# Start-up and steady-state reordering in the hand-synchronised DLRM tower: constant-load semaphores, weight splitting, one-hot prefetch and PE order

A Trainium2 kernel in raw Bass, reviewed for correctness before it was run.

## The reference

~~~python
import numpy as np
import jax
import jax.numpy as jnp
def _softmax(x, axis=-1):
    return jax.nn.softmax(x, axis=axis)
def _gelu(x):
    return jax.nn.gelu(x, approximate=True)
def _silu(x):
    return jax.nn.silu(x)
def _sigmoid(x):
    return jax.nn.sigmoid(x)
def _layernorm(x, axis=-1, eps=1e-05):
    m = jnp.mean(x, axis=axis, keepdims=True)
    v = jnp.var(x, axis=axis, keepdims=True)
    return (x - m) / jnp.sqrt(v + eps)
def _scatter_add(tgt, idx, src, axis=0):
    return tgt.at[idx].add(src)
def _segment_sum(src, seg, n):
    return jax.ops.segment_sum(src, seg, n)
kernel_name = 'mk_dlrm_tower_d1_rec_r8_887ed9'
def setup_inputs(seed: int=0):
    np.random.seed(seed)
    _w = jnp.asarray
    def _rec_inputs():
        import jax
        import jax.numpy as jnp
        _tk = jax.random.key(seed)
        ids = jnp.stack([jax.random.randint(jax.random.fold_in(_tk, 200 + f), (2048,), 0, v, jnp.int32) for f, v in enumerate([1250, 125000, 12500, 1000, 12500, 12500, 12500, 1000, 1250, 1000, 1000, 1000, 12500, 1000, 1250, 1000, 12500, 1000, 12500, 12500, 1250, 1000, 1000, 12500, 1000, 1000])], axis=1)
        tbl_0 = 0.05 * jax.random.normal(jax.random.fold_in(_tk, 500 + 0), (1250, 128), jnp.float32)
        tbl_1 = 0.05 * jax.random.normal(jax.random.fold_in(_tk, 500 + 1), (125000, 128), jnp.float32)
        tbl_2 = 0.05 * jax.random.normal(jax.random.fold_in(_tk, 500 + 2), (12500, 128), jnp.float32)
        tbl_3 = 0.05 * jax.random.normal(jax.random.fold_in(_tk, 500 + 3), (1000, 128), jnp.float32)
        tbl_4 = 0.05 * jax.random.normal(jax.random.fold_in(_tk, 500 + 4), (12500, 128), jnp.float32)
        tbl_5 = 0.05 * jax.random.normal(jax.random.fold_in(_tk, 500 + 5), (12500, 128), jnp.float32)
        tbl_6 = 0.05 * jax.random.normal(jax.random.fold_in(_tk, 500 + 6), (12500, 128), jnp.float32)
        tbl_7 = 0.05 * jax.random.normal(jax.random.fold_in(_tk, 500 + 7), (1000, 128), jnp.float32)
        tbl_8 = 0.05 * jax.random.normal(jax.random.fold_in(_tk, 500 + 8), (1250, 128), jnp.float32)
        tbl_9 = 0.05 * jax.random.normal(jax.random.fold_in(_tk, 500 + 9), (1000, 128), jnp.float32)
        tbl_10 = 0.05 * jax.random.normal(jax.random.fold_in(_tk, 500 + 10), (1000, 128), jnp.float32)
        tbl_11 = 0.05 * jax.random.normal(jax.random.fold_in(_tk, 500 + 11), (1000, 128), jnp.float32)
        tbl_12 = 0.05 * jax.random.normal(jax.random.fold_in(_tk, 500 + 12), (12500, 128), jnp.float32)
        tbl_13 = 0.05 * jax.random.normal(jax.random.fold_in(_tk, 500 + 13), (1000, 128), jnp.float32)
        tbl_14 = 0.05 * jax.random.normal(jax.random.fold_in(_tk, 500 + 14), (1250, 128), jnp.float32)
        tbl_15 = 0.05 * jax.random.normal(jax.random.fold_in(_tk, 500 + 15), (1000, 128), jnp.float32)
        tbl_16 = 0.05 * jax.random.normal(jax.random.fold_in(_tk, 500 + 16), (12500, 128), jnp.float32)
        tbl_17 = 0.05 * jax.random.normal(jax.random.fold_in(_tk, 500 + 17), (1000, 128), jnp.float32)
        tbl_18 = 0.05 * jax.random.normal(jax.random.fold_in(_tk, 500 + 18), (12500, 128), jnp.float32)
        tbl_19 = 0.05 * jax.random.normal(jax.random.fold_in(_tk, 500 + 19), (12500, 128), jnp.float32)
        tbl_20 = 0.05 * jax.random.normal(jax.random.fold_in(_tk, 500 + 20), (1250, 128), jnp.float32)
        tbl_21 = 0.05 * jax.random.normal(jax.random.fold_in(_tk, 500 + 21), (1000, 128), jnp.float32)
        tbl_22 = 0.05 * jax.random.normal(jax.random.fold_in(_tk, 500 + 22), (1000, 128), jnp.float32)
        tbl_23 = 0.05 * jax.random.normal(jax.random.fold_in(_tk, 500 + 23), (12500, 128), jnp.float32)
        tbl_24 = 0.05 * jax.random.normal(jax.random.fold_in(_tk, 500 + 24), (1000, 128), jnp.float32)
        tbl_25 = 0.05 * jax.random.normal(jax.random.fold_in(_tk, 500 + 25), (1000, 128), jnp.float32)
        _rk = jax.random.fold_in(_tk, 7)
        r_dense_features = -0.000520686 + 1.00062 * jax.random.normal(jax.random.fold_in(_rk, 101), (2048, 128), jnp.float32)
        W_top1 = 0.0405887 * jax.random.normal(jax.random.fold_in(_tk, 801), (607, 512), jnp.float32)
        W_top2 = 0.0441942 * jax.random.normal(jax.random.fold_in(_tk, 802), (512, 256), jnp.float32)
        W_top3 = 0.0625 * jax.random.normal(jax.random.fold_in(_tk, 803), (256, 1), jnp.float32)
        b_top1 = jnp.zeros((512,), jnp.float32)
        b_top2 = jnp.zeros((256,), jnp.float32)
        return (r_dense_features, ids, tbl_0, tbl_1, tbl_2, tbl_3, tbl_4, tbl_5, tbl_6, tbl_7, tbl_8, tbl_9, tbl_10, tbl_11, tbl_12, tbl_13, tbl_14, tbl_15, tbl_16, tbl_17, tbl_18, tbl_19, tbl_20, tbl_21, tbl_22, tbl_23, tbl_24, tbl_25, W_top1, b_top1, W_top2, b_top2, W_top3)
    r_dense_features, ids, tbl_0, tbl_1, tbl_2, tbl_3, tbl_4, tbl_5, tbl_6, tbl_7, tbl_8, tbl_9, tbl_10, tbl_11, tbl_12, tbl_13, tbl_14, tbl_15, tbl_16, tbl_17, tbl_18, tbl_19, tbl_20, tbl_21, tbl_22, tbl_23, tbl_24, tbl_25, W_top1, b_top1, W_top2, b_top2, W_top3 = _rec_inputs()
    def _L0_rec_setup():
        import jax, jax.numpy as jnp
        import numpy as np
        NUM_SPARSE = 26
        EMBED_DIM = 128
        BATCH = 2048
        key = jax.random.key(seed)
        k1, k2 = jax.random.split(key)
        dense_features = jax.random.normal(k1, (BATCH, EMBED_DIM), dtype=jnp.float32)
        sparse_features = jax.random.normal(k2, (BATCH, NUM_SPARSE, EMBED_DIM), dtype=jnp.float32)
        return {'dense_features': dense_features, 'sparse_features': sparse_features}
    _L0_rec_all = _L0_rec_setup()
    _L0_rec_in = {k: v for k, v in _L0_rec_all.items() if k in ()}
    del _L0_rec_all
    return {'r_dense_features': r_dense_features, 'ids': ids, 'tbl_0': tbl_0, 'tbl_1': tbl_1, 'tbl_2': tbl_2, 'tbl_3': tbl_3, 'tbl_4': tbl_4, 'tbl_5': tbl_5, 'tbl_6': tbl_6, 'tbl_7': tbl_7, 'tbl_8': tbl_8, 'tbl_9': tbl_9, 'tbl_10': tbl_10, 'tbl_11': tbl_11, 'tbl_12': tbl_12, 'tbl_13': tbl_13, 'tbl_14': tbl_14, 'tbl_15': tbl_15, 'tbl_16': tbl_16, 'tbl_17': tbl_17, 'tbl_18': tbl_18, 'tbl_19': tbl_19, 'tbl_20': tbl_20, 'tbl_21': tbl_21, 'tbl_22': tbl_22, 'tbl_23': tbl_23, 'tbl_24': tbl_24, 'tbl_25': tbl_25, 'W_top1': W_top1, 'b_top1': b_top1, 'W_top2': W_top2, 'b_top2': b_top2, 'W_top3': W_top3}
def reference(r_dense_features, ids, tbl_0, tbl_1, tbl_2, tbl_3, tbl_4, tbl_5, tbl_6, tbl_7, tbl_8, tbl_9, tbl_10, tbl_11, tbl_12, tbl_13, tbl_14, tbl_15, tbl_16, tbl_17, tbl_18, tbl_19, tbl_20, tbl_21, tbl_22, tbl_23, tbl_24, tbl_25, W_top1, b_top1, W_top2, b_top2, W_top3):
    import jax
    import jax.numpy as jnp
    def _L0_rec_ref(dense_features, sparse_features):
        import jax, jax.numpy as jnp
        import numpy as np
        NUM_SPARSE = 26
        EMBED_DIM = 128
        BATCH = 2048
        F = NUM_SPARSE + 1
        combined = jnp.concatenate([dense_features[:, None, :], sparse_features], axis=1)
        interactions = jnp.einsum('bfd,bgd->bfg', combined, combined)
        iu, ju = jnp.triu_indices(F, k=1)
        interactions_flat = interactions[:, iu, ju]
        return jnp.concatenate([dense_features, interactions_flat], axis=1)
    e = jnp.stack([tbl_0[ids[:, 0]], tbl_1[ids[:, 1]], tbl_2[ids[:, 2]], tbl_3[ids[:, 3]], tbl_4[ids[:, 4]], tbl_5[ids[:, 5]], tbl_6[ids[:, 6]], tbl_7[ids[:, 7]], tbl_8[ids[:, 8]], tbl_9[ids[:, 9]], tbl_10[ids[:, 10]], tbl_11[ids[:, 11]], tbl_12[ids[:, 12]], tbl_13[ids[:, 13]], tbl_14[ids[:, 14]], tbl_15[ids[:, 15]], tbl_16[ids[:, 16]], tbl_17[ids[:, 17]], tbl_18[ids[:, 18]], tbl_19[ids[:, 19]], tbl_20[ids[:, 20]], tbl_21[ids[:, 21]], tbl_22[ids[:, 22]], tbl_23[ids[:, 23]], tbl_24[ids[:, 24]], tbl_25[ids[:, 25]]], axis=1)
    z = _L0_rec_ref(r_dense_features, e)
    z = z.reshape(z.shape[0], -1)
    h = jnp.concatenate([z, r_dense_features], axis=1)
    h = jnp.maximum(h @ W_top1 + b_top1, 0.0)
    h = jnp.maximum(h @ W_top2 + b_top2, 0.0)
    y = h @ W_top3
    return y
_drawn_inputs = setup_inputs
def setup_inputs(seed=0):
    import zlib
    import numpy as np
    out = dict(_drawn_inputs(seed))
    spreads = {'b_top1': (0.0, 0.1), 'b_top2': (0.0, 0.1)}
    factors = {}
    for name, (base, spread) in spreads.items():
        noise = np.random.default_rng([zlib.crc32(name.encode()), seed]).standard_normal(out[name].shape)
        drawn = base * np.exp(spread * noise) if base else spread * noise
        out[name] = jnp.asarray(drawn.astype(out[name].dtype))
    for name, factor in factors.items():
        out[name] = (out[name] * factor).astype(out[name].dtype)
    return out
~~~

## The kernel before

This version passed the check below.

~~~python
from contextlib import ExitStack
import concourse.bass as bass
import numpy as np
from concourse import mybir
BATCH, FIELDS, DIM = 2048, 26, 128
FEATURES = FIELDS + 1
SMALL_ROWS = 1000
ONEHOT = [3, 7, 9, 10, 11, 13, 15, 17, 21]
GATHER = [f for f in range(FIELDS) if f not in ONEHOT]
SLOTS = [0] + [1 + f for f in GATHER] + [1 + f for f in ONEHOT]
HALF = 128
BLOCK = 2 * HALF
BLOCKS = BATCH // BLOCK
SHIFTS = FEATURES // 2
PAIR_F = 9
PAIR_CHUNKS = FEATURES // PAIR_F
PAIR_ROWS = PAIR_F * SHIFTS
N1, N2 = 512, 256
def build_tower(nc, dense_t, gather_ids, onehot_ids, tables, small_tables, row_numbers,
                identity, w1_pairs, w1_dense, b1, w2, b2, w3, out):
    f32, f32r, i32 = mybir.dt.float32, mybir.dt.float32r, mybir.dt.int32
    ALU, ACT = mybir.AluOpType, mybir.ActivationFunctionType
    NG, NO = len(GATHER), len(ONEHOT)
    GROUP = 4
    GROUPS = [(s, min(GROUP, NG - s)) for s in range(0, NG, GROUP)]
    NGR = len(GROUPS)
    TCHUNKS = 8
    TPART = SMALL_ROWS // TCHUNKS
    UNITS = [range(k, min(k + 2, NO)) for k in range(0, NO, 2)]
    NU = len(UNITS)
    QUADS, QROWS = 4, 32
    BANK_ROWS = QROWS // 2
    WRAP = FEATURES + SHIFTS
    TB = BLOCK // QUADS
    XCHUNKS = PAIR_CHUNKS + 1
    K1, K2 = N1 // 128, N2 // 128
    scratch = nc.dram_tensor("interaction_scratch", (FEATURES, WRAP, QUADS, TB), f32,
                             kind="Internal").ap()
    ctx = ExitStack()
    with ctx:
        def sb(name, shape, dt=f32):
            return ctx.enter_context(nc.sbuf_tensor(name, shape, dt))
        def sem(name):
            return ctx.enter_context(nc.semaphore(name))
        ident = sb("ident", [128, 128])
        rownum = sb("rownum", [TPART, TCHUNKS])
        idx = [sb(f"idx{h}", [128, NG], i32) for h in range(2)]
        oh_ids = sb("oh_ids", [TPART, NO, BLOCK], i32)
        rows = [sb(f"rows{h}", [128, NG, DIM]) for h in range(2)]
        EW = HALF * FEATURES
        emb = [sb(f"emb{h}", [128, EW + 32 - FEATURES]) for h in range(2)]
        tbl = [sb(f"tbl_{p}", [TPART, NO, TCHUNKS, DIM], f32r) for p in ("hi", "lo")]
        onehot = [sb(f"onehot{s}", [TPART, TCHUNKS, BLOCK], f32r) for s in range(2)]
        dense = sb("dense", [128, BLOCK])
        inter = sb("inter", [128, WRAP, TB])
        x = sb("x", [128, XCHUNKS, BLOCK])
        xr = [sb(f"x_{p}", [128, XCHUNKS, BLOCK], f32r) for p in ("hi", "lo")]
        w1r = [sb(f"w1_{p}", [128, XCHUNKS, N1], f32r) for p in ("hi", "lo")]
        w2r = [sb(f"w2_{p}", [128, K1, N2], f32r) for p in ("hi", "lo")]
        w3s = sb("w3s", [128, K2])
        b1s = sb("b1s", [128, K1])
        b2s = sb("b2s", [128, K2])
        h1 = sb("h1", [128, K1, BLOCK])
        h1r = [sb(f"h1_{p}", [128, K1, BLOCK], f32r) for p in ("hi", "lo")]
        h2 = sb("h2", [128, K2, BLOCK])
        stage = [t[:, :, :].rearrange("p c b -> p (c b)") for t in (x, h1)]
        ycol = sb("ycol", [128, 2 * BLOCKS])
        yrow = sb("yrow", [2 * BLOCKS, 128])
        def pb(name):
            return ctx.enter_context(nc.psum_tensor(name, [128, 512], f32))
        ps_t = [pb(f"ps_t{b}") for b in range(2)]
        ps_o = [pb(f"ps_o{b}") for b in range(2)]
        ps_g = [pb(f"ps_g{b}") for b in range(2)]
        ps_m = [pb(f"ps_m{b}") for b in range(2)]
        last_l1 = [p[:, 0:BLOCK] for p in (ps_m[0], ps_o[0], ps_o[1], ps_t[0])]
        last_l2 = [p[:, 0:BLOCK] for p in ps_g]
        consts_loaded = sem("consts_loaded")
        stage_loaded = [sem(f"stage_loaded{s}") for s in range(2)]
        idx_loaded = [sem(f"idx_loaded{h}") for h in range(2)]
        oh_ids_loaded = sem("oh_ids_loaded")
        dense_loaded = sem("dense_loaded")
        gathered = [[sem(f"gathered{h}_{g}") for g in range(NGR)] for h in range(2)]
        stage_split = sem("stage_split")
        onehot_ready = sem("onehot_ready")
        onehot_used = sem("onehot_used")
        onehot_placed = sem("onehot_placed")
        dense_placed = sem("dense_placed")
        transposed = sem("transposed")
        rows_placed = sem("rows_placed")
        gram_done = sem("gram_done")
        gram_copied = sem("gram_copied")
        inter_stored = sem("inter_stored")
        x_loaded = [sem(f"x_loaded{c}") for c in range(XCHUNKS)]
        stage_hi = sem("stage_hi")
        w1_dense_added = sem("w1_dense_added")
        x_hi = sem("x_hi")
        h1_hi = sem("h1_hi")
        x_split = sem("x_split")
        l1_done = sem("l1_done")
        h1_ready = sem("h1_ready")
        h1_split = sem("h1_split")
        l2_done = sem("l2_done")
        h2_ready = sem("h2_ready")
        l3_done = sem("l3_done")
        y_copied = sem("y_copied")
        y_turned = sem("y_turned")
        y_row = sem("y_row")
        pool_step, sp_step, dve_step = sem("pool_step"), sem("sp_step"), sem("dve_step")
        out_stored = sem("out_stored")
        def wait(eng, s, value):
            if not isinstance(value, int) or value > 0:
                eng.wait_ge(s, value)
        items = [(small_tables[k].rearrange("(p c) d -> p (c d)", c=TCHUNKS), TPART, TCHUNKS * DIM)
                 for k in range(NO)]
        items += [(w1_pairs[:, 0:2, :].rearrange("p c n -> p (c n)"), PAIR_ROWS, 2 * N1),
                  (w1_pairs[:, 2, :], PAIR_ROWS, N1),
                  (w1_dense.rearrange("p c n -> p (c n)"), 128, 2 * N1),
                  (w2.rearrange("p c n -> p (c n)"), 128, K1 * N2)]
        DENSE_ITEM = NO + 2
        def split_of(n):
            if n < NO:
                parts = [t[:, n, :, :].rearrange("p c d -> p (c d)") for t in tbl]
            elif n == NO:
                parts = [t[0:PAIR_ROWS, 0:2, :].rearrange("p c n -> p (c n)") for t in w1r]
            elif n == NO + 1:
                parts = [t[0:PAIR_ROWS, 2, :] for t in w1r]
            elif n == DENSE_ITEM:
                parts = [t[:, PAIR_CHUNKS, :] for t in w1r]
            else:
                parts = [t[:, :, :].rearrange("p c n -> p (c n)") for t in w2r]
            return (N1 if n in (NO + 1, DENSE_ITEM) else 1024, *parts)
        block = ctx.enter_context(nc.Block())
        @block.sync
        def _(sp):
            def load_idx(i, h):
                sp.dma_start(idx[h][:, :], gather_ids[2 * i + h]).then_inc(idx_loaded[h], 16)
            def load_oh_ids(i):
                src = onehot_ids[i]
                sp.dma_start(oh_ids[:, :, :].rearrange("p k b -> p (k b)"),
                             src.to_broadcast([TPART, NO * BLOCK])).then_inc(oh_ids_loaded, 16)
            def load_dense(i):
                sp.dma_start(dense[:, :], dense_t[i]).then_inc(dense_loaded, 16)
            def load_stage(n):
                src, r, w = items[n]
                if n >= 2:
                    sp.wait_ge(stage_split, n - 1)
                sp.dma_start(stage[n % 2][0:r, 0:w], src).then_inc(stage_loaded[n % 2], 16)
            def next_idx(i, h):
                sp.wait_ge(transposed, NGR * (2 * i + h + 1))
                sp.sem_inc(sp_step, 1)
                load_idx(i + 1, h)
            def next_dense(i):
                sp.wait_ge(dense_placed, 2 * (i + 1))
                sp.sem_inc(sp_step, 1)
                load_dense(i + 1)
            def next_oh_ids(i):
                sp.wait_ge(onehot_ready, NO * (i + 1))
                sp.sem_inc(sp_step, 1)
                load_oh_ids(i + 1)
            def next_block_loads(i):
                next_dense(i)
                next_idx(i, 0)
                next_oh_ids(i)
                next_idx(i, 1)
            def turn_interactions(i):
                wait(sp, x_split, XCHUNKS * i)
                sp.sem_inc(sp_step, 1)
                sp.dma_start(x[:, PAIR_CHUNKS, :], dense_t[i]).then_inc(x_loaded[PAIR_CHUNKS], 16)
                sp.wait_ge(gram_copied, 8 * (i + 1))
                sp.sem_inc(sp_step, 1)
                for j in range(QUADS):
                    sp.dma_start(scratch[:, :, j, :], inter[QROWS * j:QROWS * j + FEATURES, :, :]
                                 ).then_inc(inter_stored, 16)
                sp.wait_ge(inter_stored, 16 * QUADS * (i + 1))
                for c in range(PAIR_CHUNKS):
                    src = bass.AP(tensor=scratch.tensor,
                                  offset=(PAIR_F * c * (WRAP + 1) + 1) * BLOCK,
                                  ap=[[(WRAP + 1) * BLOCK, PAIR_F], [BLOCK, SHIFTS], [1, BLOCK]])
                    sp.dma_start(x[0:PAIR_ROWS, c, :], src).then_inc(x_loaded[c], 16)
            load_idx(0, 0)
            load_idx(0, 1)
            sp.dma_start(rownum[:, :], row_numbers).then_inc(consts_loaded, 16)
            load_oh_ids(0)
            load_stage(0)
            load_stage(1)
            load_dense(0)
            for dst, src in ((ident, identity), (w3s, w3), (b1s, b1), (b2s, b2)):
                sp.dma_start(dst[:, :], src).then_inc(consts_loaded, 16)
            for n in range(2, len(items)):
                if n == NO:
                    next_dense(0)
                    next_idx(0, 0)
                if n == NO + 1:
                    next_oh_ids(0)
                load_stage(n)
            next_idx(0, 1)
            sp.wait_ge(stage_split, len(items))
            turn_interactions(0)
            with sp.Fori(1, BLOCKS - 1) as i:
                next_block_loads(i)
                turn_interactions(i)
            turn_interactions(BLOCKS - 1)
            sp.wait_ge(y_row, 1)
            sp.dma_start(out, yrow[:, :]).then_inc(out_stored, 16)
            sp.wait_ge(out_stored, 16)
        @block.gpsimd
        def _(pool):
            def gather_half(i, h):
                pool.wait_ge(idx_loaded[h], 16 * (i + 1))
                for g, (s, n) in enumerate(GROUPS):
                    wait(pool, transposed, 2 * NGR * (i - 1) + NGR * h + g + 1)
                    pool.sem_inc(pool_step, 1)
                    for k in range(s, s + n):
                        pool.indirect_dma_start(
                            rows[h][:, k, :], None, tables[k],
                            bass.IndirectOffsetOnAxis(ap=idx[h][:, k:k + 1], axis=0),
                        ).then_inc(gathered[h][g], 16)
            gather_half(0, 0)
            gather_half(0, 1)
            with pool.Fori(1, BLOCKS) as i:
                gather_half(i, 0)
                gather_half(i, 1)
        @block.tensor
        def _(pe):
            def onehot_lookups(i, fields):
                for k in fields:
                    u = k // 2
                    if isinstance(i, int) and i == 0:
                        pe.wait_ge(stage_split, k + 1)
                    pe.wait_ge(onehot_ready, NO * i + k + 1)
                    if k % 2 == 0:
                        wait(pe, onehot_placed, 2 * (NU * i + (u - 1 if u else 0)))
                    o = ps_o[u % 2][:, BLOCK * (k % 2):BLOCK * (k % 2 + 1)]
                    for c in range(TCHUNKS):
                        for p in range(2):
                            mm = pe.matmul(o, tbl[p][:, k, c, :], onehot[k % 2][:, c, :],
                                           start=(c + p == 0), stop=(c == TCHUNKS - 1 and p == 1))
                    mm.then_inc(onehot_used, 1)
            def transposes(i, h, g):
                s, n = GROUPS[g]
                q = NGR * h + g
                pe.wait_ge(gathered[h][g], 16 * n * (i + 1))
                wait(pe, rows_placed, 2 * NGR * i + q - 1)
                for k in range(n):
                    mm = pe.transpose(ps_t[q % 2][:, 128 * k:128 * (k + 1)], rows[h][:, s + k, :],
                                      ident[:, :])
                mm.then_inc(transposed, 1)
            def grams(i, h, q):
                if q == 0:
                    pe.wait_ge(rows_placed, 2 * NGR * i + NGR * (h + 1))
                    pe.wait_ge(onehot_placed, 2 * NU * (i + 1))
                    pe.wait_ge(dense_placed, 2 * (i + 1))
                wait(pe, gram_copied, 2 * (4 * i + 2 * h + q - 1))
                for u in range(BANK_ROWS):
                    for j in range(QUADS):
                        a = (QROWS * j + BANK_ROWS * q + u) * FEATURES
                        mm = pe.matmul(
                            ps_g[q][QROWS * j:QROWS * (j + 1), FEATURES * u:FEATURES * (u + 1)],
                            emb[h][:, a:a + QROWS], emb[h][:, a:a + FEATURES],
                            start=True, stop=True, tile_position=(0, QROWS * j))
                mm.then_inc(gram_done, 1)
            def split_products(o, w, v, chunks, n, ready=None):
                terms = [(c, a, b) for c in chunks for a, b in ((0, 0), (0, 1), (1, 0))]
                for m, (c, a, b) in enumerate(terms):
                    if ready and (a, b) == (0, 0):
                        pe.wait_ge(*ready(c))
                    r = PAIR_ROWS if w is w1r and c < PAIR_CHUNKS else 128
                    mm = pe.matmul(o, w[a][0:r, c, 128 * n:128 * (n + 1)], v[b][0:r, c, :],
                                   start=(m == 0), stop=(m == len(terms) - 1))
                return mm
            def layer1(m, n):
                if n == 0:
                    wait(pe, h2_ready, K2 * m)
                if n == 2:
                    wait(pe, y_copied, m)
                o = ps_m[n // 2][:, BLOCK * (n % 2):BLOCK * (n % 2 + 1)]
                order = (PAIR_CHUNKS, *range(PAIR_CHUNKS))
                split_products(o, w1r, xr, order, n,
                               (lambda c: (x_split, XCHUNKS * m + order.index(c) + 1)) if n == 0 else None
                               ).then_inc(l1_done, 1)
            def layer2(m, n):
                if n == 0:
                    pe.wait_ge(h1_split, K1 * (m + 1))
                o = ps_m[0][:, BLOCK * n:BLOCK * (n + 1)]
                split_products(o, w2r, h1r, range(K1), n).then_inc(l2_done, 1)
            def layer3(m):
                pe.wait_ge(h2_ready, K2 * (m + 1))
                for t in range(2):
                    for c in range(K2):
                        mm = pe.matmul(ps_m[1][:, t:t + 1], h2[:, c, 128 * t:128 * (t + 1)],
                                       w3s[:, c:c + 1], start=(c == 0), stop=(c == K2 - 1))
                mm.then_inc(l3_done, 1)
            def last_layers(m):
                pe.wait_ge(h2_ready, K2 * m)
                pe.wait_ge(rows_placed, 2 * NGR * (m + 1))
                pe.wait_ge(onehot_placed, 2 * NU * (m + 1))
                for k, c in enumerate((PAIR_CHUNKS, *range(PAIR_CHUNKS))):
                    pe.wait_ge(x_split, XCHUNKS * m + k + 1)
                    r = PAIR_ROWS if c < PAIR_CHUNKS else 128
                    for n in range(K1):
                        for a, b in ((0, 0), (0, 1), (1, 0)):
                            mm = pe.matmul(last_l1[n], w1r[a][0:r, c, 128 * n:128 * (n + 1)],
                                           xr[b][0:r, c, :], start=(k + a + b == 0),
                                           stop=(k == XCHUNKS - 1 and a == 1))
                        if k == XCHUNKS - 1:
                            mm.then_inc(l1_done, 1)
                for c in range(K1):
                    pe.wait_ge(h1_split, K1 * m + c + 1)
                    if c == 0:
                        pe.wait_ge(gram_copied, 8 * (m + 1))
                    for n in range(K2):
                        for a, b in ((0, 0), (0, 1), (1, 0)):
                            mm = pe.matmul(last_l2[n], w2r[a][:, c, 128 * n:128 * (n + 1)],
                                           h1r[b][:, c, :], start=(c + a + b == 0),
                                           stop=(c == K1 - 1 and a == 1))
                        if c == K1 - 1:
                            mm.then_inc(l2_done, 1)
            def body(i, first=False, last=False):
                if first:
                    onehot_lookups(i, UNITS[0])
                for u in range(1, NU):
                    transposes(i, 0, u - 1)
                    onehot_lookups(i, UNITS[u])
                for g in range(NU - 1, NGR):
                    transposes(i, 0, g)
                if first:
                    grams(i, 0, 0)
                    for g in range(NGR):
                        transposes(i, 1, g)
                    grams(i, 0, 1)
                    onehot_lookups(i + 1, UNITS[0][:1])
                    grams(i, 1, 0)
                    onehot_lookups(i + 1, UNITS[0][1:])
                    grams(i, 1, 1)
                    return
                layer1(i - 1, 0)
                grams(i, 0, 0)
                layer1(i - 1, 1)
                transposes(i, 1, 0)
                transposes(i, 1, 1)
                grams(i, 0, 1)
                layer1(i - 1, 2)
                if last:
                    for g in range(2, NGR):
                        transposes(i, 1, g)
                    layer1(i - 1, 3)
                    grams(i, 1, 0)
                    grams(i, 1, 1)
                    layer2(i - 1, 0)
                    layer2(i - 1, 1)
                    layer3(i - 1)
                    return
                transposes(i, 1, 2)
                layer1(i - 1, 3)
                for g in range(3, NGR - 1):
                    transposes(i, 1, g)
                layer2(i - 1, 0)
                transposes(i, 1, NGR - 1)
                onehot_lookups(i + 1, UNITS[0][:1])
                grams(i, 1, 0)
                layer2(i - 1, 1)
                grams(i, 1, 1)
                onehot_lookups(i + 1, UNITS[0][1:])
                layer3(i - 1)
            pe.wait_ge(consts_loaded, 16 * 5)
            body(0, first=True)
            pe.wait_ge(stage_split, len(items))
            with pe.Fori(1, BLOCKS - 1) as i:
                body(i)
            body(BLOCKS - 1, last=True)
            last_layers(BLOCKS - 1)
            pe.wait_ge(y_copied, BLOCKS - 1)
            layer3(BLOCKS - 1)
            pe.wait_ge(y_copied, BLOCKS)
            pe.transpose(ps_t[0][0:2 * BLOCKS, 0:128], ycol[:, :], ident[:, :]).then_inc(y_turned, 1)
        @block.scalar
        def _(act):
            def split_hi(n):
                w, hi, lo = split_of(n)
                if n == DENSE_ITEM:
                    act.wait_ge(w1_dense_added, 1)
                act.wait_ge(stage_loaded[n % 2], 16 * (n // 2 + 1))
                nc.scalar.activation(hi, stage[n % 2][0:items[n][1], 0:w], ACT.Copy
                                     ).then_inc(stage_hi, 1)
            def emb_view(h):
                return emb[h][:, 0:EW].rearrange("d (r f) -> d r f", f=FEATURES)
            def place_onehot(i, u):
                if u == 0:
                    wait(act, gram_done, 4 * i)
                n = len(UNITS[u])
                act.wait_ge(onehot_used, NO * i + 2 * u + n)
                f = 1 + NG + 2 * u
                for h in range(2):
                    src = ps_o[u % 2][:, 0:BLOCK * n].rearrange(
                        "d (k j h t) -> d k j h t", k=n, h=2, t=QROWS)[:, :, :, h, :]
                    dst = emb_view(h)[:, :, f:f + n].rearrange("d (j t) k -> d k j t", t=QROWS)
                    nc.scalar.activation(dst, src, ACT.Copy).then_inc(onehot_placed, 1)
            def place_rows(i, h, g):
                if g == 0:
                    wait(act, gram_done, 4 * (i - 1) + 2 * (h + 1))
                s, n = GROUPS[g]
                q = NGR * h + g
                act.wait_ge(transposed, 2 * NGR * i + q + 1)
                src = ps_t[q % 2][:, 0:128 * n].rearrange("d (k r) -> d r k", r=128)
                nc.scalar.activation(emb_view(h)[:, :, 1 + s:1 + s + n], src, ACT.Copy
                                     ).then_inc(rows_placed, 1)
            def copy_grams(i, h, q):
                if h == 0 and q == 0:
                    wait(act, inter_stored, 16 * QUADS * i)
                act.wait_ge(gram_done, 4 * i + 2 * h + q + 1)
                src = ps_g[q][:, 0:BANK_ROWS * FEATURES].rearrange("p (t g) -> p g t", g=FEATURES)
                t = QROWS * h + BANK_ROWS * q
                nc.scalar.activation(inter[:, 0:FEATURES, t:t + BANK_ROWS], src, ACT.Copy
                                     ).then_inc(gram_copied, 1)
                nc.scalar.activation(inter[:, FEATURES:WRAP, t:t + BANK_ROWS], src[:, 0:SHIFTS, :],
                                     ACT.Copy).then_inc(gram_copied, 1)
            def relu1(m, bank):
                if bank == 0:
                    wait(act, h1_split, K1 * m)
                act.wait_ge(l1_done, K1 * m + 2 * bank + 2)
                for n in (2 * bank, 2 * bank + 1):
                    nc.scalar.activation(h1[:, n, :], ps_m[bank][:, BLOCK * (n % 2):BLOCK * (n % 2 + 1)],
                                         ACT.Relu, bias=b1s[:, n:n + 1]).then_inc(h1_ready, 1)
            def relu2(m):
                wait(act, l3_done, m)
                act.wait_ge(l2_done, K2 * (m + 1))
                for n in range(K2):
                    nc.scalar.activation(h2[:, n, :], ps_m[0][:, BLOCK * n:BLOCK * (n + 1)],
                                         ACT.Relu, bias=b2s[:, n:n + 1]).then_inc(h2_ready, 1)
            def body(i, first=False, last=False):
                if first:
                    for k in (*UNITS[0], *UNITS[1]):
                        split_hi(k)
                place_onehot(i, 0)
                for u in range(1, NU):
                    place_rows(i, 0, u - 1)
                    if first and u + 1 < NU:
                        for k in UNITS[u + 1]:
                            split_hi(k)
                    place_onehot(i, u)
                for g in range(NU - 1, NGR):
                    place_rows(i, 0, g)
                if first:
                    for n in range(NO, len(items)):
                        split_hi(n)
                    copy_grams(i, 0, 0)
                    for g in range(NGR):
                        place_rows(i, 1, g)
                    copy_grams(i, 0, 1)
                    copy_grams(i, 1, 0)
                    copy_grams(i, 1, 1)
                    return
                copy_grams(i, 0, 0)
                relu1(i - 1, 0)
                place_rows(i, 1, 0)
                place_rows(i, 1, 1)
                copy_grams(i, 0, 1)
                for g in range(2, NGR):
                    place_rows(i, 1, g)
                    if g == 2 and not last:
                        relu1(i - 1, 1)
                if last:
                    relu1(i - 1, 1)
                copy_grams(i, 1, 0)
                if not last:
                    relu2(i - 1)
                copy_grams(i, 1, 1)
                if last:
                    relu2(i - 1)
            def last_relus(m):
                act.wait_ge(h1_split, K1 * m)
                for n in range(K1):
                    act.wait_ge(l1_done, K1 * m + n + 1)
                    nc.scalar.activation(h1[:, n, :], last_l1[n], ACT.Relu, bias=b1s[:, n:n + 1]
                                         ).then_inc(h1_ready, 1)
                act.wait_ge(l3_done, m)
                for n in range(K2):
                    act.wait_ge(l2_done, K2 * m + n + 1)
                    nc.scalar.activation(h2[:, n, :], last_l2[n], ACT.Relu, bias=b2s[:, n:n + 1]
                                         ).then_inc(h2_ready, 1)
            act.wait_ge(consts_loaded, 16 * 5)
            body(0, first=True)
            with act.Fori(1, BLOCKS - 1) as i:
                body(i)
            body(BLOCKS - 1, last=True)
            last_relus(BLOCKS - 1)
        @block.vector
        def _(dve):
            def split_lo(n):
                r = items[n][1]
                w, hi, lo = split_of(n)
                s = stage[n % 2]
                if n == DENSE_ITEM:
                    dve.wait_ge(stage_loaded[n % 2], 16 * (n // 2 + 1))
                    nc.vector.tensor_tensor(s[:, 0:N1], s[:, 0:N1], s[:, N1:2 * N1], ALU.add
                                            ).then_inc(w1_dense_added, 1)
                dve.wait_ge(stage_hi, n + 1)
                nc.vector.tensor_tensor(lo, s[0:r, 0:w], hi.bitcast(f32), ALU.subtract
                                        ).then_inc(stage_split, 1)
            def make_onehot(i, k):
                if k == 0:
                    dve.wait_ge(oh_ids_loaded, 16 * (i + 1))
                wait(dve, onehot_used, NO * i + (k - 1 if k else 0))
                for c in range(TCHUNKS):
                    op = nc.vector.tensor_scalar(onehot[k % 2][:, c, :], oh_ids[:, k, :],
                                                 rownum[:, c:c + 1], None, ALU.is_equal)
                op.then_inc(onehot_ready, 1)
            def place_dense(i):
                dve.wait_ge(dense_loaded, 16 * (i + 1))
                wait(dve, gram_done, 4 * i)
                for h in range(2):
                    src = dense[:, :].rearrange("d (j h t) -> d j h t", h=2, t=QROWS)[:, :, h, :]
                    dst = emb[h][:, 0:EW].rearrange("d (j t f) -> d j t f", t=QROWS, f=FEATURES)
                    nc.vector.tensor_copy(dst[:, :, :, 0], src).then_inc(dense_placed, 1)
            def split_x(m, c):
                k = (c + 1) % XCHUNKS
                if k == 0:
                    wait(dve, l1_done, K1 * m)
                r = 128 if c == PAIR_CHUNKS else PAIR_ROWS
                dve.wait_ge(x_loaded[c], 16 * (m + 1))
                nc.vector.tensor_copy(xr[0][0:r, c, :], x[0:r, c, :]).then_inc(x_hi, 1)
                dve.wait_ge(x_hi, XCHUNKS * m + k + 1)
                nc.vector.tensor_tensor(xr[1][0:r, c, :], x[0:r, c, :],
                                        xr[0][0:r, c, :].bitcast(f32), ALU.subtract
                                        ).then_inc(x_split, 1)
            def split_h1(m):
                wait(dve, l2_done, K2 * m)
                for n in range(K1):
                    dve.wait_ge(h1_ready, K1 * m + n + 1)
                    nc.vector.tensor_copy(h1r[0][:, n, :], h1[:, n, :]).then_inc(h1_hi, 1)
                    dve.wait_ge(h1_hi, K1 * m + n + 1)
                    nc.vector.tensor_tensor(h1r[1][:, n, :], h1[:, n, :],
                                            h1r[0][:, n, :].bitcast(f32), ALU.subtract
                                            ).then_inc(h1_split, 1)
            def copy_y(m):
                dve.wait_ge(l3_done, m + 1)
                dve.sem_inc(dve_step, 1)
                nc.vector.tensor_copy(ycol[:, bass.ds(2 * m, 2)], ps_m[1][:, 0:2]
                                      ).then_inc(y_copied, 1)
            dve.wait_ge(consts_loaded, 16 * 5)
            for h in range(2):
                nc.vector.memset(emb[h][:, EW:], 0.0)
            place_dense(0)
            for k in range(NO):
                split_lo(k)
                make_onehot(0, k)
            for k in range(2):
                make_onehot(1, k)
            for n in range(NO, len(items)):
                split_lo(n)
            def body(i, last=False):
                for k in range(2, 5):
                    make_onehot(i, k)
                place_dense(i)
                for k in range(5, NO):
                    make_onehot(i, k)
                for c in (PAIR_CHUNKS, *range(PAIR_CHUNKS)):
                    split_x(i - 1, c)
                if not last:
                    make_onehot(i + 1, 0)
                split_h1(i - 1)
                if not last:
                    make_onehot(i + 1, 1)
                    copy_y(i - 1)
            with dve.Fori(1, BLOCKS - 1) as i:
                body(i)
            body(BLOCKS - 1, last=True)
            for c in (PAIR_CHUNKS, *range(PAIR_CHUNKS)):
                split_x(BLOCKS - 1, c)
            copy_y(BLOCKS - 2)
            split_h1(BLOCKS - 1)
            copy_y(BLOCKS - 1)
            dve.wait_ge(y_turned, 1)
            nc.vector.tensor_copy(yrow[:, :], ps_t[0][0:2 * BLOCKS, 0:128]).then_inc(y_row, 1)
def kernel(**inputs):
    import concourse.bacc as bacc
    from concourse.bass_utils import run_bass_kernel_spmd
    a = {k: np.asarray(v) for k, v in inputs.items()}
    ids = a["ids"].reshape(BLOCKS, 4, 2, 32, FIELDS)
    gather_ids = ids[..., GATHER].transpose(0, 2, 1, 3, 4).reshape(2 * BLOCKS, HALF, len(GATHER))
    onehot_ids = a["ids"].reshape(BLOCKS, BLOCK, FIELDS)[..., ONEHOT].transpose(0, 2, 1)
    dense_t = a["r_dense_features"].reshape(BLOCKS, BLOCK, DIM).transpose(0, 2, 1)
    w1 = a["W_top1"]
    row_of, n = {}, DIM
    for f in range(FEATURES):
        for g in range(f + 1, FEATURES):
            row_of[f, g] = n
            n += 1
    order = [row_of[tuple(sorted((SLOTS[f], SLOTS[(f + k) % FEATURES])))]
             for f in range(FEATURES) for k in range(1, SHIFTS + 1)]
    w1_pairs = w1[order].reshape(PAIR_CHUNKS, PAIR_ROWS, N1).transpose(1, 0, 2)
    w1_dense = np.stack([w1[:DIM], w1[n:]], axis=1)
    named = {
        "dense_t": dense_t,
        "gather_ids": gather_ids,
        "onehot_ids": onehot_ids.reshape(BLOCKS, 1, len(ONEHOT) * BLOCK),
        "tables": [a[f"tbl_{f}"] for f in GATHER],
        "small_tables": [a[f"tbl_{f}"] for f in ONEHOT],
        "row_numbers": np.arange(SMALL_ROWS, dtype=np.float32).reshape(SMALL_ROWS // 8, 8),
        "identity": np.eye(128, dtype=np.float32),
        "w1_pairs": w1_pairs,
        "w1_dense": w1_dense,
        "b1": a["b_top1"].reshape(N1 // 128, 128).T,
        "w2": a["W_top2"].reshape(N1 // 128, 128, N2).transpose(1, 0, 2),
        "b2": a["b_top2"].reshape(N2 // 128, 128).T,
        "w3": a["W_top3"].reshape(N2 // 128, 128).T,
    }
    nc = bacc.Bacc("TRN2", target_bir_lowering=False, num_devices=1)
    arrays = {}
    def declare(name, array):
        array = np.ascontiguousarray(array)
        arrays[name] = array
        return nc.dram_tensor(name, array.shape, mybir.dt.from_np(array.dtype), kind="ExternalInput").ap()
    args = {}
    for name, v in named.items():
        args[name] = ([declare(f"{name}_{n}", t) for n, t in enumerate(v)] if isinstance(v, list)
                      else declare(name, v))
    args["out"] = nc.dram_tensor("out", (2 * BLOCKS, HALF), mybir.dt.float32, kind="ExternalOutput").ap()
    build_tower(nc, **args)
    result = run_bass_kernel_spmd(nc, [arrays], core_ids=[0])
    return result.results[0]["out"].reshape(BATCH, 1)
~~~

## The change

The change shortens the prologue and smooths the pipelined loop. One semaphore for five constant loads becomes three, so no engine waits for all five constants any more, and the SP loads are reordered to put the first-needed data in front. The hi/lo split of the MLP weights moves entirely to the Vector engine, so the Scalar engine can go straight on to the gram copies. The third one-hot of each block is built one trip earlier, and both halves of layer 2 now run together after the third gram of a block.

~~~diff
--- before.py
+++ after.py
@@ -73,9 +73,11 @@
         ps_g = [pb(f"ps_g{b}") for b in range(2)]
         ps_m = [pb(f"ps_m{b}") for b in range(2)]
         last_l1 = [p[:, 0:BLOCK] for p in (ps_m[0], ps_o[0], ps_o[1], ps_t[0])]
         last_l2 = [p[:, 0:BLOCK] for p in ps_g]
-        consts_loaded = sem("consts_loaded")
+        rownum_loaded = sem("rownum_loaded")
+        ident_loaded = sem("ident_loaded")
+        w3_biases_loaded = sem("w3_biases_loaded")
         stage_loaded = [sem(f"stage_loaded{s}") for s in range(2)]
         idx_loaded = [sem(f"idx_loaded{h}") for h in range(2)]
         oh_ids_loaded = sem("oh_ids_loaded")
         dense_loaded = sem("dense_loaded")
@@ -177,16 +179,17 @@
                                   offset=(PAIR_F * c * (WRAP + 1) + 1) * BLOCK,
                                   ap=[[(WRAP + 1) * BLOCK, PAIR_F], [BLOCK, SHIFTS], [1, BLOCK]])
                     sp.dma_start(x[0:PAIR_ROWS, c, :], src).then_inc(x_loaded[c], 16)
             load_idx(0, 0)
+            load_stage(0)
+            sp.dma_start(rownum[:, :], row_numbers).then_inc(rownum_loaded, 16)
+            load_oh_ids(0)
+            load_stage(1)
+            sp.dma_start(ident[:, :], identity).then_inc(ident_loaded, 16)
+            load_dense(0)
             load_idx(0, 1)
-            sp.dma_start(rownum[:, :], row_numbers).then_inc(consts_loaded, 16)
-            load_oh_ids(0)
-            load_stage(0)
-            load_stage(1)
-            load_dense(0)
-            for dst, src in ((ident, identity), (w3s, w3), (b1s, b1), (b2s, b2)):
-                sp.dma_start(dst[:, :], src).then_inc(consts_loaded, 16)
+            for dst, src in ((w3s, w3), (b1s, b1), (b2s, b2)):
+                sp.dma_start(dst[:, :], src).then_inc(w3_biases_loaded, 16)
             for n in range(2, len(items)):
                 if n == NO:
                     next_dense(0)
                     next_idx(0, 0)
@@ -351,21 +354,21 @@
                     layer3(i - 1)
                     return
                 transposes(i, 1, 2)
                 layer1(i - 1, 3)
-                for g in range(3, NGR - 1):
+                for g in range(3, NGR):
                     transposes(i, 1, g)
-                layer2(i - 1, 0)
-                transposes(i, 1, NGR - 1)
                 onehot_lookups(i + 1, UNITS[0][:1])
                 grams(i, 1, 0)
+                layer2(i - 1, 0)
                 layer2(i - 1, 1)
                 grams(i, 1, 1)
                 onehot_lookups(i + 1, UNITS[0][1:])
                 layer3(i - 1)
-            pe.wait_ge(consts_loaded, 16 * 5)
+            pe.wait_ge(ident_loaded, 16)
             body(0, first=True)
             pe.wait_ge(stage_split, len(items))
+            pe.wait_ge(w3_biases_loaded, 16 * 3)
             with pe.Fori(1, BLOCKS - 1) as i:
                 body(i)
             body(BLOCKS - 1, last=True)
             last_layers(BLOCKS - 1)
@@ -376,10 +379,8 @@
         @block.scalar
         def _(act):
             def split_hi(n):
                 w, hi, lo = split_of(n)
-                if n == DENSE_ITEM:
-                    act.wait_ge(w1_dense_added, 1)
                 act.wait_ge(stage_loaded[n % 2], 16 * (n // 2 + 1))
                 nc.scalar.activation(hi, stage[n % 2][0:items[n][1], 0:w], ACT.Copy
                                      ).then_inc(stage_hi, 1)
             def emb_view(h):
@@ -440,10 +441,8 @@
                     place_onehot(i, u)
                 for g in range(NU - 1, NGR):
                     place_rows(i, 0, g)
                 if first:
-                    for n in range(NO, len(items)):
-                        split_hi(n)
                     copy_grams(i, 0, 0)
                     for g in range(NGR):
                         place_rows(i, 1, g)
                     copy_grams(i, 0, 1)
@@ -477,10 +476,10 @@
                 for n in range(K2):
                     act.wait_ge(l2_done, K2 * m + n + 1)
                     nc.scalar.activation(h2[:, n, :], last_l2[n], ACT.Relu, bias=b2s[:, n:n + 1]
                                          ).then_inc(h2_ready, 1)
-            act.wait_ge(consts_loaded, 16 * 5)
             body(0, first=True)
+            act.wait_ge(w3_biases_loaded, 16 * 3)
             with act.Fori(1, BLOCKS - 1) as i:
                 body(i)
             body(BLOCKS - 1, last=True)
             last_relus(BLOCKS - 1)
@@ -493,8 +492,12 @@
                 if n == DENSE_ITEM:
                     dve.wait_ge(stage_loaded[n % 2], 16 * (n // 2 + 1))
                     nc.vector.tensor_tensor(s[:, 0:N1], s[:, 0:N1], s[:, N1:2 * N1], ALU.add
                                             ).then_inc(w1_dense_added, 1)
+                    dve.wait_ge(w1_dense_added, 1)
+                if n >= NO:
+                    dve.wait_ge(stage_loaded[n % 2], 16 * (n // 2 + 1))
+                    nc.vector.tensor_copy(hi, s[0:r, 0:w]).then_inc(stage_hi, 1)
                 dve.wait_ge(stage_hi, n + 1)
                 nc.vector.tensor_tensor(lo, s[0:r, 0:w], hi.bitcast(f32), ALU.subtract
                                         ).then_inc(stage_split, 1)
             def make_onehot(i, k):
@@ -536,21 +539,24 @@
                 dve.wait_ge(l3_done, m + 1)
                 dve.sem_inc(dve_step, 1)
                 nc.vector.tensor_copy(ycol[:, bass.ds(2 * m, 2)], ps_m[1][:, 0:2]
                                       ).then_inc(y_copied, 1)
-            dve.wait_ge(consts_loaded, 16 * 5)
             for h in range(2):
                 nc.vector.memset(emb[h][:, EW:], 0.0)
-            place_dense(0)
             for k in range(NO):
                 split_lo(k)
+                if k == 0:
+                    dve.wait_ge(rownum_loaded, 16)
                 make_onehot(0, k)
-            for k in range(2):
+                if k == 1:
+                    place_dense(0)
+            split_lo(NO)
+            for k in range(3):
                 make_onehot(1, k)
-            for n in range(NO, len(items)):
+            for n in range(NO + 1, len(items)):
                 split_lo(n)
             def body(i, last=False):
-                for k in range(2, 5):
+                for k in range(3, 5):
                     make_onehot(i, k)
                 place_dense(i)
                 for k in range(5, NO):
                     make_onehot(i, k)
@@ -560,8 +566,9 @@
                     make_onehot(i + 1, 0)
                 split_h1(i - 1)
                 if not last:
                     make_onehot(i + 1, 1)
+                    make_onehot(i + 1, 2)
                     copy_y(i - 1)
             with dve.Fori(1, BLOCKS - 1) as i:
                 body(i)
             body(BLOCKS - 1, last=True)
~~~

## The check

The check is the build for the chip, then a run in the instruction-level simulator with its race detector on. The run must end, and the outputs must be finite and agree with the reference within bounds. The ways it can end:

A. it passes
B. a data race: two accesses to the same memory (SBUF, PSUM or DRAM) that nothing orders, a PSUM bank conflict among them
C. a semaphore race: a wait that different increments can meet, or an increment or clear that is not ordered with a wait and can change what the wait sees
D. deadlock or hang: instructions wait on each other for ever, whether the build finds the cycle, the simulator stops, or the run times out
E. NaN or inf turns up in an output or on the way
F. wrong values: finite, but they differ from the reference by more than the check allows
G. a read of memory that was never written or still holds another tile's data, or an access out of bounds
H. the build refuses the kernel: no space, an operand or instruction that the hardware rules do not allow, or a check of the builder such as low-precision accumulation
I. the chip stops the program with an error

## The review, before the run

Constants used: NO=9, NG=17, NGR=5, NU=5, BLOCKS=8, XCHUNKS=4, K1=4, K2=2, and 13 stage items.

**Riskiest place: the prologue on DVE.** `make_onehot(1, 2)` now sits before items 10..12 are split, and it waits for `onehot_used >= 10`. That is PE's lookup (1,0), which follows `grams(0,0,0)`, all `transposes(0,1,g)` and `grams(0,0,1)`.
- These PE steps need `rows_placed`, `onehot_placed >= 10` and `dense_placed >= 2`.
- ACT supplies the placements without touching items 9..12, because the loop `for n in range(NO, len(items)): split_hi(n)` is gone. With that loop kept there would be a cycle; without it there is none.
- Lookup (1,0) needs `onehot_ready >= 10`, from `make_onehot(1, 0)`, which DVE runs earlier.
- That one needs `oh_ids_loaded >= 32`. SP issues the load at n == 10, after `load_stage(9)` and `onehot_ready >= 9`.
- `load_stage(9)` follows `transposed >= 5` and `dense_placed >= 2`. Neither depends on `split_lo(9)`.
- `load_stage(11)` needs `stage_split >= 10`, met by `split_lo(9)`. `load_stage(12)` needs 11, met by `split_lo(10)`. No cycle.

**`stage_hi` with two incrementing engines.** ACT gives 1..9 and DVE gives 10..13. DVE passed `stage_hi >= 9` in `split_lo(8)` before its first own increment, so every wait has one possible set of increments.

**Same-engine hazards on DVE.** The in-place dense add is followed by `dve.wait_ge(w1_dense_added, 1)`. The hi copy is followed by `dve.wait_ge(stage_hi, n + 1)` before the subtract reads it. The explicit waits cover the same-engine read-after-write that the Trainium skill's VectorE page warns of.

**Stage buffers aliasing `x` and `h1`.** `stage_loaded` targets match the loads: item 9 is 80, item 10 is 96, item 11 is 96, item 12 is 112. Item n overwrites item n-2 only after `stage_split >= n - 1`. SP waits for 13 before loading `x`. ACT's first write of `h1` follows `l1_done`, and PE waits for 13 before layer 1.

**One-hot slots.** (i,2) uses `onehot[0]`, last read by lookup (i,0). The wait 9i+1 covers it. (i,3) waits for 9i+2. Each block still builds every k once: from block 1 on, 0..2 ahead, then `range(3, 5)` and `range(5, NO)`. Block 7 gets 0..2 from trip i=6. `oh_ids` is reloaded only at `onehot_ready >= 9(i+1)`, and `make_onehot(i + 1, 0)`, earlier on DVE, waits for that load on `oh_ids_loaded`, so early k=2 reads the new block.

**Steady-state cycle check.** DVE's `make_onehot(i + 1, 2)` needs lookup (i+1,0), which PE issues before layer 2. It comes after `split_h1(i - 1)`, so it cannot withhold `h1_split`. `copy_y(i - 1)` needs layer 3, which needs only `make_onehot(i + 1, 1)` from that DVE tail.

**PE reorder.** `transposes(i,1,4)` waits `rows_placed >= 10i+8`, given by `place_rows(i,1,2)`, which ACT runs before `relu1(i-1,1)`. `grams(i,1,0)` needs `rows_placed >= 10i+10` and `gram_copied >= 8i+2`; no ACT step before these needs layer 2. ACT's `relu2` follows `copy_grams(i,1,0)`, and both layer 2 halves follow that gram on PE. `grams(i,1,1)` needs `gram_copied >= 8i+4`, already given.

**PSUM.** Layer 2 overwrites `ps_m[0]` after `h1_split`, hence after ACT's reads. `ps_m[1]` is still guarded by `y_copied`. `ps_t` and `ps_o` waits are unchanged.

**Constants.** `ident` is read by PE after `ident_loaded`. `rownum` is read after its wait at k == 0. `w3s` is guarded on PE and `b1s`, `b2s` on ACT by the full count of 48. ACT's Copy work in block 0 reads none of them.

**Memset tail of `emb`.** It still precedes `place_dense(0)` in DVE order, and PE waits `dense_placed`.

**Shapes and numerics.** The hi copies use 117 or 128 rows and widths 1024 or 512, matching `split_of`. Copying fp32 to float32r on DVE is already done in `split_x`, and the low part is taken from the rounded value.

Least trust goes to the DVE prologue, with its long wait chain and the shared `stage_hi`.

Chances: A 92%, B 2%, C 2%, D 2%, E 0.3%, F 0.7%, G 0.4%, H 0.4%, I 0.2%.

Forecast: A

## The result

The version passed the check.

## Why

The check passed, so the engine orders below produced neither a reported race nor a stall in that run. The slips described are not run.

**DVE prologue.** In DVE code order, after the loop over the nine tables, `split_lo(NO)` comes first, then `make_onehot(1, 0)`, `make_onehot(1, 1)` and `make_onehot(1, 2)`, then `split_lo` for items 10 to 12.
- `make_onehot(1, 2)` waits for `onehot_used` at 9 + 1 = 10, which is lookup (1,0).
- On PE that lookup stands after `grams(0, 0, 0)`, the five `transposes(0, 1, g)` and `grams(0, 0, 1)`. `grams(0, 0, 1)` needs no gram copy, since its `gram_copied` target is 0. The last three of those transposes need `rows_placed` at 6, 7 and 8, which ACT raises in `place_rows(0, 1, 0)` to `place_rows(0, 1, 2)`, after `copy_grams(0, 0, 0)`.
- ACT now reaches `copy_grams(0, 0, 0)` directly after `place_rows(0, 0, 4)`. Nothing on PE or ACT before lookup (1,0) needs items 9 to 12.

Keeping ACT's old loop would have closed a cycle. On ACT, the wait for `w1_dense_added` in `split_hi(11)` stands before `copy_grams(0, 0, 0)`. On DVE, `make_onehot(1, 2)` stands before `split_lo(11)`, which raises that semaphore. ACT would wait for DVE, DVE for lookup (1,0) on PE, and PE, in `transposes(0, 1, 2)`, for ACT's `place_rows(0, 1, 0)`, which stands after that loop. The hoist of `split_lo(NO)` is not what prevents this, because no step up to lookup (1,0) reads what `split_lo(NO)` writes.

**`stage_hi` with two sources.** ACT increments it nine times, for items 0 to 8. DVE passes `dve.wait_ge(stage_hi, n + 1)` with n = 8 before it adds its own four. No wait can be met by a different mix of increments.

**Same-engine reads on DVE.** The dense sum is written in place and then read by the new hi copy. `dve.wait_ge(w1_dense_added, 1)` separates the two. The `stage_hi` wait separates the hi copy from the subtract. The Trainium skill's page "VectorE: DVE Perf Modes" says program order alone does not make such a read safe, so dropping the first wait would leave that read unordered.

**Stage buffers.** The waits for items 9 to 12 are 80, 96, 96 and 112, equal to five, six, six and seven loads on their slots. A slot is refilled only after `stage_split >= n - 1`, raised by the subtract, which itself follows the finished hi copy.

**Steady state.** Per block from block 1 on, one-hots 0 to 2 are built ahead and 3 to 8 inside `body`, so `onehot_ready` still rises by 9. Leaving `range(2, 5)` would have built k = 2 twice and made it rise by 10 per trip.

At the end of the DVE body the order is `split_h1(i - 1)`, `make_onehot(i + 1, 1)`, `make_onehot(i + 1, 2)`, `copy_y(i - 1)`. On PE, lookup (i+1,1) stands before `layer3(i - 1)`. If `copy_y` stood before `make_onehot(i + 1, 1)`, DVE would wait for layer 3 while PE waited for that one-hot.

**PE order.** Both layer 2 halves now follow `grams(i, 1, 0)`, and ACT's `relu2(i - 1)` follows `copy_grams(i, 1, 0)`. `grams(i, 1, 1)` needs `gram_copied >= 8i + 4`, given by the two copy pairs for h = 0.

**Constants.** `rownum_loaded` and `ident_loaded` each count one load. `w3_biases_loaded` is waited for at its full total of 48, before the first use of `w3s` on PE and of `b1s` and `b2s` on ACT. A smaller value would not say which of the three loads had landed.

The result does not show which waits were ever held, nor whether the new order is faster. It also does not compare DVE's rounding to float32r with ACT's. The low part is the staged value minus whichever high part was written, so the pair stays consistent.

## On a chip

No chip run is shown, so speed and float32r rounding on silicon stay open. The Trainium skill's SBUF page says a Vector op in a 2-port mode locks GpSimd out of the shared port pair. The weight copies moved to DVE could therefore delay descriptor generation for Pool's gathers, which would cost time rather than correctness.

## The review in hindsight

The forecast was right. The deciding step was following `make_onehot(1, 2)` to `onehot_used >= 10`, then to lookup (1,0) on PE, and from there to ACT's placements. It tied the move of the weight split to that longer wait: "With that loop kept there would be a cycle; without it there is none." The other useful step was checking that DVE had passed `stage_hi >= 9` before its own first increment.

One statement is loose: layer 3 "needs only `make_onehot(i + 1, 1)` from that DVE tail". Layer 3 follows `layer2`, which waits for `h1_split`, so it also needs `split_h1(i - 1)`. That call stands earlier in the same DVE body, so the conclusion is unaffected. The review also did not mention the later `load_idx(0, 1)`. It is still issued before any waiting stage load, and Pool waits on `idx_loaded[1]`.

## What to carry to other kernels

When a producer is moved one trip ahead in a hand-synchronised kernel, follow its new wait through every engine back to the waiting engine, in the prologue as well as the loop. Work that moves between engines takes its semaphore with it: check that the old engine's last increment is consumed before the new engine's first. Where the moved work now writes and reads on the same Vector engine, look for an explicit wait between the two. When one semaphore is split into several, find the first reader of each constant on each engine and check that its wait is for the full count.
